# MoE dispatch and expert hidden layer: the fp16 high-part copies move from the Pool engine to the Scalar engine, with software-pipelined issue order

A Trainium2 kernel in raw Bass, reviewed for correctness before it was run.

## The reference

~~~python
import numpy as np
import jax
import jax.numpy as jnp
def _softmax(x, axis=-1):
    return jax.nn.softmax(x, axis=axis)
def _gelu(x):
    return jax.nn.gelu(x, approximate=True)
def _silu(x):
    return jax.nn.silu(x)
def _sigmoid(x):
    return jax.nn.sigmoid(x)
def _layernorm(x, axis=-1, eps=1e-05):
    m = jnp.mean(x, axis=axis, keepdims=True)
    v = jnp.var(x, axis=axis, keepdims=True)
    return (x - m) / jnp.sqrt(v + eps)
def _scatter_add(tgt, idx, src, axis=0):
    return tgt.at[idx].add(src)
def _segment_sum(src, seg, n):
    return jax.ops.segment_sum(src, seg, n)
kernel_name = 'mk_seq_preln_d1_jaxref_r4_4bebd8'
def setup_inputs(seed: int=0):
    np.random.seed(seed)
    _w = jnp.asarray
    def _L0_attn_setup():
        import jax, jax.numpy as jnp
        import numpy as np
        B, T, D, C = (8, 512, 256, 128)
        key = jax.random.key(seed)
        ks = jax.random.split(key, 16)
        s = 1.0 / np.sqrt(D)
        so = 1.0 / np.sqrt(C)
        return {'x': jax.random.normal(ks[0], (B, T, D), jnp.float32), 'Wq': jax.random.normal(ks[1], (D, C), jnp.float32) * s, 'bq': jax.random.normal(ks[2], (C,), jnp.float32) * 0.01, 'Wk': jax.random.normal(ks[3], (D, C), jnp.float32) * s, 'bk': jax.random.normal(ks[4], (C,), jnp.float32) * 0.01, 'Wv': jax.random.normal(ks[5], (D, C), jnp.float32) * s, 'bv': jax.random.normal(ks[6], (C,), jnp.float32) * 0.01, 'Wa': jax.random.normal(ks[7], (D, 1), jnp.float32) * s, 'ba': jax.random.normal(ks[8], (1,), jnp.float32) * 0.01, 'Wb': jax.random.normal(ks[9], (D, 1), jnp.float32) * s, 'bb': jax.random.normal(ks[10], (1,), jnp.float32) * 0.01, 'Wg': jax.random.normal(ks[11], (D, C), jnp.float32) * s, 'bg': jax.random.normal(ks[12], (C,), jnp.float32) * 0.01, 'Wo': jax.random.normal(ks[13], (C, D), jnp.float32) * so, 'bo': jax.random.normal(ks[14], (D,), jnp.float32) * 0.01}
    _L0_attn_in = _L0_attn_setup()
    def _L0_ffn_setup():
        import jax, jax.numpy as jnp
        import numpy as np
        EPS = 1e-12
        def rms_norm(t, gamma):
            n = jnp.maximum(jnp.linalg.norm(t, axis=-1, keepdims=True), EPS)
            scale = jnp.sqrt(jnp.asarray(t.shape[-1], t.dtype))
            return t / n * scale * gamma
        key = jax.random.key(seed)
        ks = jax.random.split(key, 4)
        b, s, d = (4, 1024, 256)
        e, t = (8, 128)
        hidden = 4 * d
        return {'x': jax.random.normal(ks[0], (b, s, d), dtype=jnp.float32), 'gamma_x': jnp.ones((d,), dtype=jnp.float32), 'gamma_slot': jnp.ones((d,), dtype=jnp.float32), 'slot_embeds': jax.random.normal(ks[1], (e, t, d), dtype=jnp.float32), 'w1': jax.random.normal(ks[2], (d, hidden), dtype=jnp.float32) * (1.0 / np.sqrt(d)), 'w2': jax.random.normal(ks[3], (hidden, d), dtype=jnp.float32) * (1.0 / np.sqrt(hidden))}
    _L0_ffn_in = _L0_ffn_setup()
    _d = {'L0_attn_x': _L0_attn_in['x'], 'L0_attn_Wq': _L0_attn_in['Wq'], 'L0_attn_bq': _L0_attn_in['bq'], 'L0_attn_Wk': _L0_attn_in['Wk'], 'L0_attn_bk': _L0_attn_in['bk'], 'L0_attn_Wv': _L0_attn_in['Wv'], 'L0_attn_bv': _L0_attn_in['bv'], 'L0_attn_Wa': _L0_attn_in['Wa'], 'L0_attn_ba': _L0_attn_in['ba'], 'L0_attn_Wb': _L0_attn_in['Wb'], 'L0_attn_bb': _L0_attn_in['bb'], 'L0_attn_Wg': _L0_attn_in['Wg'], 'L0_attn_bg': _L0_attn_in['bg'], 'L0_attn_Wo': _L0_attn_in['Wo'], 'L0_attn_bo': _L0_attn_in['bo'], 'L0_ffn_gamma_x': _L0_ffn_in['gamma_x'], 'L0_ffn_gamma_slot': _L0_ffn_in['gamma_slot'], 'L0_ffn_slot_embeds': _L0_ffn_in['slot_embeds'], 'L0_ffn_w1': _L0_ffn_in['w1'], 'L0_ffn_w2': _L0_ffn_in['w2']}
    _x0 = _d['L0_attn_x']
    _d['L0_attn_x'] = jax.random.normal(jax.random.fold_in(jax.random.key(seed), 1), (4, 2048, 256), dtype=_x0.dtype)
    del _x0
    return _d
def reference(L0_attn_x, L0_attn_Wq, L0_attn_bq, L0_attn_Wk, L0_attn_bk, L0_attn_Wv, L0_attn_bv, L0_attn_Wa, L0_attn_ba, L0_attn_Wb, L0_attn_bb, L0_attn_Wg, L0_attn_bg, L0_attn_Wo, L0_attn_bo, L0_ffn_gamma_x, L0_ffn_gamma_slot, L0_ffn_slot_embeds, L0_ffn_w1, L0_ffn_w2):
    def _L0_attn_ref(x, Wq, bq, Wk, bk, Wv, bv, Wa, ba, Wb, bb, Wg, bg, Wo, bo):
        import jax, jax.numpy as jnp
        import numpy as np
        B, T, D, C = (8, 512, 256, 128)
        Bn = x.shape[0]
        Cn = Wq.shape[1]
        q = x @ Wq + bq
        k = x @ Wk + bk
        v = x @ Wv + bv
        k = k / jnp.maximum(jnp.linalg.norm(k, axis=-1, keepdims=True), 1e-12)
        alpha = jax.nn.sigmoid(x @ Wa + ba)
        beta = jax.nn.sigmoid(x @ Wb + bb)
        gate = jax.nn.sigmoid(x @ Wg + bg)
        I = jnp.eye(Cn, dtype=x.dtype)
        def step(S, ins):
            q_t, k_t, v_t, a_t, b_t, g_t = ins
            kkT = k_t[:, :, None] * k_t[:, None, :]
            trans = a_t[:, :, None] * (I - b_t[:, :, None] * kkT)
            vkT = v_t[:, :, None] * k_t[:, None, :]
            S = jnp.einsum('bij,bjk->bik', S, trans) + b_t[:, :, None] * vkT
            o = jnp.einsum('bc,bcd->bd', q_t, S) * g_t
            return (S, o)
        tfirst = lambda a: jnp.swapaxes(a, 0, 1)
        S0 = jnp.zeros((Bn, Cn, Cn), x.dtype)
        _, o = jax.lax.scan(step, S0, (tfirst(q), tfirst(k), tfirst(v), tfirst(alpha), tfirst(beta), tfirst(gate)))
        y = jnp.swapaxes(o, 0, 1) @ Wo + bo
        return y
    def _L0_ffn_ref(x, gamma_x, gamma_slot, slot_embeds, w1, w2):
        import jax, jax.numpy as jnp
        import numpy as np
        EPS = 1e-12
        def rms_norm(t, gamma):
            n = jnp.maximum(jnp.linalg.norm(t, axis=-1, keepdims=True), EPS)
            scale = jnp.sqrt(jnp.asarray(t.shape[-1], t.dtype))
            return t / n * scale * gamma
        b, s, d = x.shape
        e, t, _ = slot_embeds.shape
        xn = rms_norm(x, gamma_x)
        se = rms_norm(slot_embeds, gamma_slot)
        logits = jnp.einsum('bsd,etd->bset', xn, se)
        dispatch = jax.nn.softmax(logits, axis=1)
        slots = jnp.einsum('bsd,bset->betd', xn, dispatch)
        h = jax.nn.gelu(slots @ w1, approximate=False)
        processed = h @ w2
        combine = jax.nn.softmax(logits.reshape(b, s, e * t), axis=-1)
        out = jnp.einsum('bnd,bsn->bsd', processed.reshape(b, e * t, d), combine)
        return out
    x = L0_attn_x
    x = x + _L0_attn_ref(_layernorm(x, axis=-1), L0_attn_Wq, L0_attn_bq, L0_attn_Wk, L0_attn_bk, L0_attn_Wv, L0_attn_bv, L0_attn_Wa, L0_attn_ba, L0_attn_Wb, L0_attn_bb, L0_attn_Wg, L0_attn_bg, L0_attn_Wo, L0_attn_bo)
    x = x + _L0_ffn_ref(_layernorm(x, axis=-1), L0_ffn_gamma_x, L0_ffn_gamma_slot, L0_ffn_slot_embeds, L0_ffn_w1, L0_ffn_w2)
    return x
_drawn_inputs = setup_inputs
def setup_inputs(seed=0):
    import zlib
    import numpy as np
    out = dict(_drawn_inputs(seed))
    spreads = {'L0_ffn_gamma_x': (1.0, 0.2), 'L0_ffn_gamma_slot': (1.0, 0.2)}
    factors = {'L0_attn_bq': 6.989,
     'L0_attn_bk': 6.917,
     'L0_attn_bv': 6.536,
     'L0_attn_bg': 8.0,
     'L0_attn_bo': 3.215}
    for name, (base, spread) in spreads.items():
        noise = np.random.default_rng([zlib.crc32(name.encode()), seed]).standard_normal(out[name].shape)
        drawn = base * np.exp(spread * noise) if base else spread * noise
        out[name] = jnp.asarray(drawn.astype(out[name].dtype))
    for name, factor in factors.items():
        out[name] = (out[name] * factor).astype(out[name].dtype)
    return out
~~~

## The kernel before

This version passed the check below.

Parts that the change does not touch are left out, as marked.

~~~python
import math
from contextlib import ExitStack
import concourse.bass as bass
import numpy as np
from concourse import mybir
F32 = mybir.dt.float32
F16 = mybir.dt.float16
ALU = mybir.AluOpType
ACT = mybir.ActivationFunctionType
AX = mybir.AxisListType
P = 128
B = 4
T = 2048
D = 256
C = 128
KD = D // P
NCH = T // P
NG = 2
GB = B // NG
NL = 7
KVW = 2 * C + 2
LN_EPS = 1e-5
RMS_GUARD = 1e-24 / D
NORM_EPS2 = 1e-24
C_ID, C_MASK = 0, P
CONSTW = P * (1 + NL)
# ... lines 27 to 34 left out
def attention(nc, io, x1_dram, X_dram, XT_dram):
    held = []
    with ExitStack() as ctx:
        def sb(name, shape, dt=F32):
            return ctx.enter_context(nc.sbuf_tensor(name, shape, dt))
        def per_group(name, shape, dt=F32):
            return [sb(f"{name}{g}", shape, dt) for g in range(NG)]
        def sem(name):
            held.append(ctx.enter_context(nc.semaphore("a_" + name)))
# ... lines 44 to 81 left out
        M = per_group("M", [P, GB, P])
        moff = per_group("moff", [P, NL, GB, P])
        Z = per_group("Z", [P, GB, P])
        ZT = per_group("ZT", [P, GB, P])
        P1T = per_group("P1T", [P, GB, P])
        X0 = per_group("X0", [P, GB, C])
        S = per_group("S", [P, GB, C])
        R = per_group("R", [P, GB, C])
        U = per_group("U", [P, GB, C])
        UT = per_group("UT", [P, GB, P])
        PT = per_group("PT", [P, GB, P])
        OT = per_group("OT", [P, GB, P])
# ... lines 94 to 102 left out
        XT = per_group("XT", [P, 2, KD, GB, P], F16)
        bank = [[ctx.enter_context(nc.psum_tensor(f"a_bank{g}{n}", [P, 512], F32)) for n in range(4)]
# ... lines 105 to 120 left out
        N_CONSTS = 13 * 16
# ... lines 122 to 124 left out
        def _(sp):
# ... lines 126 to 162 left out
            load(0, 1)
            with sp.Fori(0, NCH - 1) as i:
                n = sp.snap(i + 1)
                load(n, i + 2)
                store_parts(i, n)
            store_parts(NCH - 1, NCH)
        @block.gpsimd
        def _(pool):
# ... lines 171 to 178 left out
            for g in range(NG):
                pool.sem_inc(xres_ok[g], 1)
            with pool.Fori(0, NCH) as i:
                n = pool.snap(i + 1)
                for g in range(NG):
                    pool.wait_ge(mv_ok[g], n)
# ... lines 185 to 224 left out
        def _(dve):
# ... lines 226 to 234 left out
            dve.wait_ge(consts_in, N_CONSTS)
            with dve.Fori(0, NCH) as i:
                n = dve.snap(i + 1)
                for g in range(NG):
                    dve.wait_ge(x_in[g], 16 * n)
# ... lines 240 to 343 left out
        def _(act):
# ... lines 345 to 349 left out
            act.activation(table[:, :], zeros[:, 0:1], ACT.Sigmoid)
            with act.Fori(0, NCH) as i:
                n = act.snap(i + 1)
                for g in range(NG):
                    act.wait_ge(xnT_ps[g], n)
                    act.copy(xnT[g][:, :, :, :].rearrange("p k b t -> p (k b t)"), bank[g][0][:, :])\
                        .then_inc(xnT_ok[g], 1)
                for g in range(NG):
# ... lines 358 to 368 left out
                for g in range(NG):
                    act.wait_ge(kT_ps[g], n)
                    act.copy(kT[g][:, :, :], half(g, 1)).then_inc(kT_ok[g], 1)
                for l in range(1, NL):
                    for g in range(NG):
                        act.wait_ge(ZT_ps[g], (NL - 1) * i + l)
                        act.copy(ZT[g][:, :, :], half(g, 3)).then_inc(ZT_ok[g], 1)
                    for g in range(NG):
                        act.wait_ge(P1T_ps[g], (NL - 1) * i + l)
                        act.copy(P1T[g][:, :, :], half(g, 0)).then_inc(P1T_ok[g], 1)
                for g in range(NG):
                    act.wait_ge(U_ps[g], n)
# ... lines 381 to 384 left out
                for g in range(NG):
                    act.wait_ge(UT_ps[g], n)
                    act.copy(UT[g][:, :, :], half(g, 1)).then_inc(UT_ok[g], 1)
                for g in range(NG):
                    act.wait_ge(x1_ok[g], n + 1)
                    act.dma_start(x1_dram[g * GB:(g + 1) * GB, bass.ds(i * P, P), :].rearrange("b p d -> p b d"),
                                  x1[g][:, :, :]).then_inc(x1_out[g], 16)
                for g in range(NG):
                    act.wait_ge(xf_ok[g], n)
                    act.wait_ge(X_out[g], 48 * n)
                    act.copy(Xh[g][:, :, :], xf[g][:, :, :]).then_inc(Xh_ok[g], 1)
                for g in range(NG):
                    act.wait_ge(XT_ps[g], n)
                    act.copy(XT[g][:, :, :, :, :].rearrange("p s k b t -> p (s k b t)"),
                             bank[g][2][:, :].bitcast(F16)).then_inc(XT_ok[g], 1)
            for g in range(NG):
# ... lines 401 to 403 left out
        def _(pe):
            pe.wait_ge(consts_in, N_CONSTS)
            pe.wait_ge(dve_consts, 1)
            with pe.Fori(0, NCH) as i:
                n = pe.snap(i + 1)
                for g in range(NG):
                    pe.wait_ge(xn_ok[g], n + 1)
# ... lines 411 to 523 left out
        work.close()
        with nc.Block() as clearing:
            @clearing.gpsimd
            def _(pool):
                for s in held:
                    pool.sem_clear(s)
E_SLOTS = 1024
HID = 4 * D
NS = E_SLOTS // P
NT = T // P
HS = E_SLOTS // 2
QS = HS // P
NF = HID // P
XW = D + 1
XS = D + 2
WSCALE = 64.0
ESHIFT = 12 * math.log(2)
def moe(nc, io, x1_dram, X_dram, XT_dram, out):
    with ExitStack() as ctx:
        def sb(name, shape, dt=F32):
            return ctx.enter_context(nc.sbuf_tensor("m_" + name, shape, dt))
        def two(name, shape, dt=F32):
            return [sb(f"{name}{p}", shape, dt) for p in range(2)]
        def sem(name):
            return ctx.enter_context(nc.semaphore("m_" + name))
        def sems(name):
            return [sem(f"{name}{p}") for p in range(2)]
        ident = sb("ident", [P, P])
        ident16 = sb("ident16", [P, P], F16)
        zero16 = sb("zero16", [P, XW], F16)
        L = sb("L", [P, NT, E_SLOTS])
        X = sb("X", [P, 2, NT, XS], F16)
        XT = sb("XT", [P, 2 * KD, T], F16)
        seT = sb("seT", [P, 2, KD, E_SLOTS], F16)
        w1s = sb("w1s", [P, 2, KD, HID], F16)
        w2s = sb("w2s", [P, 2, NF, D], F16)
        gx = sb("gx", [P, D])
        gs = sb("gs", [P, D])
        gx_col = sb("gx_col", [P, KD])
        neg_half = sb("neg_half", [P, NS])
        table = sb("table", [P, 2])
        slots_in = L[:, 0:2, :].rearrange("p a n -> p (a n)").rearrange("p (e d) -> p e d", d=D)
        w1_in = L[:, 2:4, :].rearrange("p a n -> p (a n)").rearrange("p (k n) -> p k n", k=KD)
        w2_in = L[:, 4:6, :].rearrange("p a n -> p (a n)").rearrange("p (f n) -> p f n", f=NF)
        slots_n = L[:, 6:8, :].rearrange("p a n -> p (a n)").rearrange("p (e d) -> p e d", d=D)
        slots_g = L[:, 8:10, :].rearrange("p a n -> p (a n)").rearrange("p (e d) -> p e d", d=D)
        w1_g = L[:, 10:12, :].rearrange("p a n -> p (a n)").rearrange("p (k n) -> p k n", k=KD)
        junk = L[:, 12:14, :].rearrange("p a n -> p (a n)").rearrange("p (e d) -> p e d", d=D)
        gxs = sb("gxs", [P, D])
        sp_h = L[:, 14, :].bitcast(F16).rearrange("p (e d) -> p e d", d=D)
        sp_l = L[:, 15, :].bitcast(F16).rearrange("p (e d) -> p e d", d=D)
        sn2 = sb("sn2", [P, NS])
        sn2g = sb("sn2g", [P, NS])
        srn = sb("srn", [P, NS])
        rmax = sb("rmax", [P, NT])
        nrm = sb("nrm", [P, NT])
        cmax = sb("cmax", [P, E_SLOTS])
        mcol = sb("mcol", [P, NS])
        mcs = sb("mcs", [P, NS])
        Mb = sb("Mb", [P, E_SLOTS])
        Dm = two("Dm", [P, HS])
        E = two("E", [P, HS])
        Eh = two("Eh", [P, HS], F16)
        El = two("El", [P, HS], F16)
        rden = sb("rden", [P, QS])
        sl = sb("sl", [P, QS, D])
        sTh = sb("sTh", [P, KD, HS], F16)
        sTl = sb("sTl", [P, KD, HS], F16)
        hf = two("hf", [P, HS])
        hh = sb("hh", [P, NF, HS], F16)
        hl = sb("hl", [P, NF, HS], F16)
        Ph = sb("Ph", [P, NS, XS], F16)
        Pl = sb("Pl", [P, NS, XS], F16)
        Ec = two("Ec", [P, E_SLOTS])
        Th = two("Th", [P, E_SLOTS], F16)
        Tl = two("Tl", [P, E_SLOTS], F16)
        cden = two("cden", [P, 1])
        x1t = two("x1t", [P, D])
        o = two("o", [P, D])
        wide = [ctx.enter_context(nc.psum_tensor(f"m_wide{n}", [P, 1024], F32)) for n in range(4)]
        lg = tp = wide[0:2]
        acc = [wide[q // 2][:, 512 * (q % 2):512 * (q % 2) + XW] for q in range(QS)]
        up = [wide[3][:, 512 * p:512 * p + HS] for p in range(2)]
        down = [wide[2][:, 512 * p:512 * p + D] for p in range(2)]
        co = [wide[2][:, 512 * p:512 * p + XW] for p in range(2)]
        in_ok, pc, sq_ok, sn_g, srn_ok, sln_ok, slg_ok, slh_ok, sll_ok = map(sem, (
            "in_ok pool_consts sq_ok sn_g srn_ok sln_ok slg_ok slh_ok sll_ok").split())
        gxs_ok, w1g_ok, w1h_ok, w2h_ok, seT_ps, seT_ok, set_up = map(sem, (
            "gxs_ok w1g_ok w1h_ok w2h_ok seT_ps seT_ok set_up").split())
        X_in, XT_in, A_dve, rm_ok, cT_ps, mc_ok, mcs_ok, Mb_ps, Mb_ok = map(sem, (
            "X_in XT_in A_dve rm_ok cT_ps mc_ok mcs_ok Mb_ps Mb_ok").split())
        cm_ok = sem("cm_ok")
        acc_ps, rd_ok, sl_ok, sT_ps, sTh_ok, sTl_ok = map(sem, "acc_ps rd_ok sl_ok sT_ps sTh_ok sTl_ok".split())
        (lg_ps, L_ok, D_ok, E_ok, Eh_ok, El_ok, B_ps, up_ps, hf_ok, hh_ok, hl_ok, dn_ps, Ph_ok, Pl_ok,
         Ec_ok, tp_ps, Th_ok, Tl_ok, co_ps, cd_ok, o_ok, o_out, x1_in) = [sems(x) for x in (
             "lg_ps L_ok D_ok E_ok Eh_ok El_ok B_ps up_ps hf_ok hh_ok hl_ok dn_ps Ph_ok Pl_ok "
             "Ec_ok tp_ps Th_ok Tl_ok co_ps cd_ok o_ok o_out x1_in").split()]
        N_IN = 7 * 16
        HB = NT // 2
        parts3 = ((0, 0), (0, 1), (1, 0))
        block = ctx.enter_context(nc.Block())
        @block.sync
        def _(sp):
            def bcast(v, n):
                return v.rearrange("(a n) -> a n", a=1).broadcast_to([P, n])
            for dst, src in (
                (ident[:, :], io["const"][:, C_ID:C_ID + P]),
                (slots_in, io["L0_ffn_slot_embeds"].rearrange("e p d -> p e d")),
                (w1_in, io["L0_ffn_w1"].rearrange("(k p) n -> p k n", p=P)),
                (w2_in, io["L0_ffn_w2"].rearrange("(f p) n -> p f n", p=P)),
                (gx[:, :], bcast(io["L0_ffn_gamma_x"], D)),
                (gs[:, :], bcast(io["L0_ffn_gamma_slot"], D)),
                (gx_col[:, :], io["L0_ffn_gamma_x"].rearrange("(k p) -> p k", p=P)),
            ):
                sp.dma_start(dst, src, allow_slow_non_contiguous=True).then_inc(in_ok, 16)
            for p in range(2):
                sp.sem_inc(o_out[p], 16)
            with sp.Fori(0, B) as b:
                nb = sp.snap(b + 1)
                sp.wait_ge(cT_ps, nb)
                sp.dma_start(XT[:, :, :], XT_dram[:, :, b, :]).then_inc(XT_in, 16)
                done = sp.snap(sp.to_reg(2 * b + 1))
                sp.wait_ge(in_ok, N_IN)
                sp.wait_ge(acc_ps, done)
                with sp.Fori(0, NT) as j:
                    for s in range(2):
                        sp.dma_start(X[:, s, bass.ds(j, 1), 0:D].rearrange("q a d -> q (a d)"),
                                     X_dram[s, b, bass.ds(j * P, P), :]).then_inc(X_in, 16)
                with sp.Fori(0, HB) as h:
                    n = sp.snap(b * HB + h + 1)
                    for p in range(2):
                        sp.wait_ge(o_ok[p], n)
                        sp.dma_start(x1t[p][:, :], x1_dram[b, bass.ds(h * 2 * P + p * P, P), :])\
                            .then_inc(x1_in[p], 16)
                    for p in range(2):
                        sp.wait_ge(o_ok[p], n + 1)
                        sp.dma_start(out[b, bass.ds(h * 2 * P + p * P, P), :], o[p][:, :]).then_inc(o_out[p], 16)
            for p in range(2):
                sp.wait_ge(o_out[p], 16 * B * HB + 16)
        @block.gpsimd
        def _(pool):
            pool.memset(neg_half[:, :], -0.5)
            pool.memset(zero16[:, :], 0.0)
            for s in range(2):
                pool.memset(X[:, s, :, D:], 1.0 - s)
            pool.memset(Ph[:, :, D:], WSCALE)
            pool.memset(Pl[:, :, D:], 0.0).then_inc(pc, 1)
            pool.wait_ge(pc, 1)
            pool.wait_ge(sq_ok, 1)
            pool.tensor_scalar(sn2g[:, :], sn2[:, :], NORM_EPS2, None, ALU.max).then_inc(sn_g, 1)
            pool.wait_ge(sn_g, 1)
            pool.tensor_tensor(srn[:, :], sn2g[:, :], neg_half[:, :], ALU.pow).then_inc(srn_ok, 1)
            with pool.Fori(0, 2 * B) as s:
                with pool.Fori(0, HB) as h:
                    for p in range(2):
                        n = pool.snap(pool.to_reg(s * HB + h + 1))
                        pool.wait_ge(pc, 1)
                        pool.wait_ge(E_ok[p], n)
                        pool.wait_ge(B_ps[p], n)
                        pool.tensor_copy(Eh[p][:, :], E[p][:, :]).then_inc(Eh_ok[p], 1)
                for f in range(NF):
                    n = pool.snap(pool.to_reg(s * (NF // 2) + f // 2 + 1))
                    pool.wait_ge(pc, 1)
                    pool.wait_ge(hf_ok[f % 2], n)
                    pool.tensor_copy(hh[:, f, :], hf[f % 2][:, :]).then_inc(hh_ok[f % 2], 1)
        @block.vector
        def _(dve):
            dve.wait_ge(in_ok, N_IN)
            dve.tensor_copy(ident16[:, :], ident[:, :])
            dve.tensor_tensor(gxs[:, :], gx[:, :], gs[:, :], ALU.mult).then_inc(gxs_ok, 1)
            dve.wait_ge(srn_ok, 1)
            for e in range(NS):
                last = dve.tensor_scalar(slots_n[:, e, :], slots_in[:, e, :], srn[:, e:e + 1], math.sqrt(D),
                                         ALU.mult, ALU.mult)
            last.then_inc(sln_ok, 1)
            dve.wait_ge(sln_ok, 1)
            dve.wait_ge(gxs_ok, 1)
            dve.tensor_tensor(slots_g, slots_n, gxs[:, :].rearrange("p (a d) -> p a d", a=1).broadcast_to([P, NS, D]),
                              ALU.mult).then_inc(slg_ok, 1)
            dve.wait_ge(slg_ok, 1)
            dve.tensor_copy(sp_h, slots_g).then_inc(slh_ok, 1)
            dve.wait_ge(slh_ok, 1)
            dve.tensor_tensor(sp_l, slots_g, sp_h, ALU.subtract).then_inc(sll_ok, 1)
            for k in range(KD):
                last = dve.tensor_scalar(w1_g[:, k, :], w1_in[:, k, :], gx_col[:, k:k + 1], WSCALE,
                                         ALU.mult, ALU.mult)
            last.then_inc(w1g_ok, 1)
            dve.tensor_scalar(w2s[:, 0, :, :], w2_in, WSCALE, None, ALU.mult).then_inc(w2h_ok, 1)
            dve.wait_ge(w1g_ok, 1)
            dve.tensor_copy(w1s[:, 0, :, :], w1_g).then_inc(w1h_ok, 1)
            dve.wait_ge(w2h_ok, 1)
            dve.scalar_tensor_tensor(w2s[:, 1, :, :], w2_in, WSCALE, w2s[:, 0, :, :], ALU.mult, ALU.subtract)
            dve.wait_ge(w1h_ok, 1)
            dve.tensor_tensor(w1s[:, 1, :, :], w1_g, w1s[:, 0, :, :], ALU.subtract).then_inc(set_up, 1)
            for p in range(2):
                dve.sem_inc(El_ok[p], 1)
                dve.sem_inc(hl_ok[p], 1)
                dve.sem_inc(Pl_ok[p], 1)
                dve.sem_inc(Tl_ok[p], 1)
                dve.sem_inc(o_ok[p], 1)
            dve.sem_inc(sl_ok, 1)
            with dve.Fori(0, B) as b:
                nb = dve.snap(b + 1)
                dve.memset(cmax[:, :], -3.0e38).then_inc(cm_ok, 1)
                with dve.Fori(0, HB) as h:
                    m = dve.snap(b * HB + h)
                    for p in range(2):
                        dve.wait_ge(L_ok[p], m + 2)
                        dve.wait_ge(cm_ok, 2 * m + nb + p)
                        dve.tensor_tensor(cmax[:, :], cmax[:, :], L[:, bass.ds(2 * h + p, 1), :]
                                          .rearrange("q a n -> q (a n)"), ALU.max).then_inc(cm_ok, 1)
                        dve.tensor_reduce(rmax[:, bass.ds(2 * h + p, 1)], L[:, bass.ds(2 * h + p, 1), :]
                                          .rearrange("q a n -> q (a n)"), AX.X, ALU.max, negate=True)\
                            .then_inc(rm_ok, 1)
                dve.wait_ge(rm_ok, NT * nb)
                dve.tensor_scalar(nrm[:, :], rmax[:, :], ESHIFT, None, ALU.add).then_inc(A_dve, 1)
                dve.wait_ge(cT_ps, nb + 1)
                dve.tensor_reduce(mcol[:, :], wide[2][:, :].rearrange("q (e t) -> q e t", t=P), AX.X, ALU.max)\
                    .then_inc(mc_ok, 1)
                dve.wait_ge(mc_ok, nb)
                dve.tensor_scalar(mcs[:, :], mcol[:, :], ESHIFT, None, ALU.subtract).then_inc(mcs_ok, 1)
                with dve.Fori(0, 2) as v:
                    s = dve.snap(2 * b + v)
                    def shifted(h, p):
                        dve.wait_ge(El_ok[p], s * HB + h + 1)
                        dve.tensor_tensor(Dm[p][:, :],
                                          L[:, bass.ds(2 * h + p, 1), bass.ds(v * HS, HS)]
                                          .rearrange("q a n -> q (a n)"),
                                          Mb[:, bass.ds(v * HS, HS)], ALU.subtract).then_inc(D_ok[p], 1)
                    def low(h, p):
                        n = s * HB + h + 1
                        dve.wait_ge(Eh_ok[p], n)
                        dve.tensor_tensor(El[p][:, :], E[p][:, :], Eh[p][:, :], ALU.subtract).then_inc(El_ok[p], 1)
                    dve.wait_ge(Mb_ok, nb)
                    shifted(0, 0)
                    with dve.Fori(0, HB - 1) as h:
                        shifted(h, 1)
                        low(h, 0)
                        shifted(h + 1, 0)
                        low(h, 1)
                    shifted(HB - 1, 1)
                    low(HB - 1, 0)
                    low(HB - 1, 1)
                    dve.wait_ge(acc_ps, s + 2)
                    for q in range(QS):
                        last = dve.reciprocal(rden[:, q:q + 1], acc[q][:, D:D + 1])
                    last.then_inc(rd_ok, 1)
                    dve.wait_ge(rd_ok, s + 1)
                    for q in range(QS):
                        last = dve.tensor_scalar(sl[:, q, :], acc[q][:, 0:D], rden[:, q:q + 1], None, ALU.mult)
                    last.then_inc(sl_ok, 1)
                    dve.wait_ge(sTh_ok, s + 1)
                    dve.tensor_tensor(sTl[:, :, :].rearrange("q k n -> q (k n)"), wide[2][:, :],
                                      sTh[:, :, :].rearrange("q k n -> q (k n)"), ALU.subtract).then_inc(sTl_ok, 1)
                    for f in range(NF):
                        dve.wait_ge(hh_ok[f % 2], s * (NF // 2) + f // 2 + 1)
                        dve.tensor_tensor(hl[:, f, :], hf[f % 2][:, :], hh[:, f, :], ALU.subtract)\
                            .then_inc(hl_ok[f % 2], 1)
                    for q in range(QS):
                        dve.wait_ge(Ph_ok[q % 2], s * (QS // 2) + q // 2 + 1)
                        at = bass.ds(v * QS + q, 1)
                        dve.tensor_tensor(Pl[:, at, 0:D].rearrange("q a n -> q (a n)"), down[q % 2],
                                          Ph[:, at, 0:D].rearrange("q a n -> q (a n)"), ALU.subtract)\
                            .then_inc(Pl_ok[q % 2], 1)
                def low_weights(h, p):
                    n = b * HB + h + 1
                    dve.wait_ge(Th_ok[p], n)
                    dve.tensor_tensor(Tl[p][:, :], tp[p][:, :], Th[p][:, :], ALU.subtract).then_inc(Tl_ok[p], 1)
                def finish(h, p):
                    n = b * HB + h + 1
                    dve.wait_ge(co_ps[p], n)
                    dve.reciprocal(cden[p][:, :], co[p][:, D:D + 1]).then_inc(cd_ok[p], 1)
                    dve.wait_ge(cd_ok[p], n)
                    dve.wait_ge(x1_in[p], 16 * n)
                    dve.wait_ge(o_out[p], 16 * n)
                    dve.scalar_tensor_tensor(o[p][:, :], co[p][:, 0:D], cden[p][:, 0:1], x1t[p][:, :],
                                             ALU.mult, ALU.add).then_inc(o_ok[p], 1)
                low_weights(0, 0)
                with dve.Fori(0, HB - 1) as h:
                    low_weights(h, 1)
                    finish(h, 0)
                    low_weights(h + 1, 0)
                    finish(h, 1)
                low_weights(HB - 1, 1)
                finish(HB - 1, 0)
                finish(HB - 1, 1)
        @block.scalar
        def _(act):
            act.wait_ge(in_ok, N_IN)
            for e in range(NS):
                last = act.activation(junk[:, e, :], slots_in[:, e, :], ACT.Square, accum_out=sn2[:, e:e + 1])
            last.then_inc(sq_ok, 1)
            for e in range(NS):
                act.wait_ge(seT_ps, e + 1)
                act.copy(seT[:, :, :, e * P:(e + 1) * P].rearrange("q s k n -> q (s k) n"),
                         lg[e % 2][:, 0:256].bitcast(F16).rearrange("q (s n) -> q s n", n=P)).then_inc(seT_ok, 1)
            act.wait_ge(set_up, 1)
            act.wait_ge(seT_ok, NS)
            for p in range(2):
                act.sem_inc(L_ok[p], 1)
            with act.Fori(0, B) as b:
                nb = act.snap(b + 1)
                with act.Fori(0, HB) as h:
                    m = act.snap(b * HB + h + 1)
                    for p in range(2):
                        act.wait_ge(pc, 1)
                        act.wait_ge(lg_ps[p], m)
                        act.copy(L[:, bass.ds(2 * h + p, 1), :].rearrange("q a n -> q (a n)"), lg[p][:, :])\
                            .then_inc(L_ok[p], 1)
                act.wait_ge(Mb_ps, nb)
                act.copy(Mb[:, :], wide[3][:, :]).then_inc(Mb_ok, 1)
                with act.Fori(0, 2) as v:
                    s = act.snap(2 * b + v)
                    act.activation(table[:, 0:1], zero16[:, 0:1], ACT.Exp)
                    with act.Fori(0, HB) as h:
                        for p in range(2):
                            act.wait_ge(D_ok[p], s * HB + h + 1)
                            act.activation(E[p][:, :], Dm[p][:, :], ACT.Exp).then_inc(E_ok[p], 1)
                    act.wait_ge(sT_ps, s + 1)
                    act.copy(sTh[:, :, :].rearrange("q k n -> q (k n)"), wide[2][:, :]).then_inc(sTh_ok, 1)
                    for f in range(NF):
                        n = s * (NF // 2) + f // 2 + 1
                        act.wait_ge(up_ps[f % 2], n)
                        act.wait_ge(hl_ok[f % 2], n)
                        act.activation(hf[f % 2][:, :], up[f % 2], ACT.Gelu, scale=1.0 / WSCALE)\
                            .then_inc(hf_ok[f % 2], 1)
                    for q in range(QS):
                        act.wait_ge(pc, 1)
                        act.wait_ge(dn_ps[q % 2], s * (QS // 2) + q // 2 + 1)
                        act.copy(Ph[:, bass.ds(v * QS + q, 1), 0:D].rearrange("q a n -> q (a n)"), down[q % 2])\
                            .then_inc(Ph_ok[q % 2], 1)
                def weights(h, p):
                    n = act.snap(b * HB + h + 1)
                    act.wait_ge(pc, 1)
                    act.wait_ge(tp_ps[p], n)
                    act.activation(Ec[p][:, :], L[:, bass.ds(2 * h + p, 1), :].rearrange("q a n -> q (a n)"),
                                   ACT.Exp, bias=nrm[:, bass.ds(2 * h + p, 1)]).then_inc(Ec_ok[p], 1)
                def high(h, p):
                    n = b * HB + h + 1
                    act.wait_ge(tp_ps[p], n + 1)
                    act.copy(Th[p][:, :], tp[p][:, :]).then_inc(Th_ok[p], 1)
                act.wait_ge(A_dve, nb)
                act.activation(table[:, 1:2], zero16[:, 0:1], ACT.Exp)
                weights(0, 0)
                with act.Fori(0, HB - 1) as h:
                    weights(h, 1)
                    high(h, 0)
                    weights(h + 1, 0)
                    high(h, 1)
                weights(HB - 1, 1)
                high(HB - 1, 0)
                high(HB - 1, 1)
        @block.tensor
        def _(pe):
            pe.wait_ge(pc, 1)
            pe.wait_ge(sll_ok, 1)
            for e in range(NS):
                if e >= 2:
                    pe.wait_ge(seT_ok, e - 1)
                half16 = lg[e % 2][:, 0:256].bitcast(F16)
                for s, part in enumerate((sp_h, sp_l)):
                    for k in range(KD):
                        at = (s * KD + k) * P
                        last = pe.transpose(half16[:, at:at + P], part[:, e, k * P:(k + 1) * P], ident16[:, :])
                last.then_inc(seT_ps, 1)
            pe.wait_ge(seT_ok, NS)
            pe.wait_ge(set_up, 1)
            for p in range(2):
                pe.sem_inc(B_ps[p], 1)
                pe.sem_inc(tp_ps[p], 1)
            pe.sem_inc(cT_ps, 1)
            pe.sem_inc(acc_ps, 1)
            with pe.Fori(0, B) as b:
                nb = pe.snap(b + 1)
                pe.wait_ge(XT_in, 16 * nb)
                turned = pe.snap(pe.to_reg(HB * b + 1))
                pe.wait_ge(pc, 1)
                for p in range(2):
                    pe.wait_ge(Tl_ok[p], turned)
                with pe.Fori(0, HB) as h:
                    m = pe.snap(b * HB + h + 1)
                    for p in range(2):
                        pe.wait_ge(L_ok[p], m)
                        for j in range(2):
                            c = 0
                            for k in range(KD):
                                for sx, ss in parts3:
                                    last = pe.matmul(lg[p][:, j * 512:(j + 1) * 512],
                                                     XT[:, sx * KD + k, bass.ds(h * 2 * P + p * P, P)],
                                                     seT[:, ss, k, j * 512:(j + 1) * 512],
                                                     start=(c == 0), stop=(c == 3 * KD - 1))
                                    c += 1
                        last.then_inc(lg_ps[p], 1)
                pe.wait_ge(cm_ok, (NT + 1) * nb)
                for p in range(2):
                    pe.wait_ge(o_ok[p], HB * b + 1)
                for e in range(NS):
                    last = pe.transpose(wide[2][:, e * P:(e + 1) * P], cmax[:, e * P:(e + 1) * P], ident[:, :])
                last.then_inc(cT_ps, 1)
                pe.wait_ge(mcs_ok, nb)
                for e in range(NS):
                    last = pe.transpose(wide[3][:, e * P:(e + 1) * P], mcs[:, e:e + 1].broadcast_to([P, P]),
                                        ident[:, :])
                last.then_inc(Mb_ps, 1)
                arrived = pe.snap(pe.to_reg(32 * NT * nb))
                pe.wait_ge(pc, 1)
                pe.wait_ge(X_in, arrived)
                with pe.Fori(0, 2) as v:
                    s = pe.snap(2 * b + v)
                    pe.wait_ge(sl_ok, s + 1)
                    for p in range(2):
                        pe.wait_ge(L_ok[p], HB * nb + 1)
                    for q in range(QS):
                        pe.matmul(acc[q], zero16[:, 0:P], zero16[:, :], start=True, stop=False)
                    with pe.Fori(0, HB) as h:
                        for p in range(2):
                            n = s * HB + h + 1
                            pe.wait_ge(El_ok[p], n + 1)
                            j = 2 * h + p
                            for q in range(QS):
                                qs = slice(q * P, (q + 1) * P)
                                for e, sx in ((Eh, 0), (Eh, 1), (El, 0)):
                                    last = pe.matmul(acc[q], e[p][:, qs],
                                                     X[:, sx, bass.ds(j, 1), 0:XW].rearrange("q a n -> q (a n)"),
                                                     start=False, stop=False)
                            last.then_inc(B_ps[p], 1)
                    for q in range(QS):
                        last = pe.matmul(acc[q], zero16[:, 0:P], zero16[:, :], start=False, stop=True)
                    last.then_inc(acc_ps, 1)
                    pe.wait_ge(sl_ok, s + 2)
                    pe.wait_ge(Pl_ok[1], s * (QS // 2) + 1)
                    for k in range(KD):
                        for q in range(QS):
                            last = pe.transpose(wide[2][:, (k * QS + q) * P:(k * QS + q + 1) * P],
                                                sl[:, q, k * P:(k + 1) * P], ident[:, :])
                    last.then_inc(sT_ps, 1)
                    pe.wait_ge(sTl_ok, s + 1)
                    sT = (sTh, sTl)
                    for f in range(NF):
                        if f >= 2:
                            pe.wait_ge(hf_ok[f % 2], s * (NF // 2) + f // 2)
                        c = 0
                        for k in range(KD):
                            for sw, ss in parts3:
                                last = pe.matmul(up[f % 2], w1s[:, sw, k, f * P:(f + 1) * P], sT[ss][:, k, :],
                                                 start=(c == 0), stop=(c == 3 * KD - 1))
                                c += 1
                        last.then_inc(up_ps[f % 2], 1)
                    for p in range(2):
                        pe.wait_ge(hl_ok[p], (s + 1) * (NF // 2) + 1)
                    hT = (hh, hl)
                    for q in range(QS):
                        if q >= 2:
                            pe.wait_ge(Pl_ok[q % 2], s * (QS // 2) + q // 2 + 1)
                        c = 0
                        for f in range(NF):
                            for sh, sw in parts3:
                                last = pe.matmul(down[q % 2], hT[sh][:, f, q * P:(q + 1) * P], w2s[:, sw, f, :],
                                                 start=(c == 0), stop=(c == 3 * NF - 1))
                                c += 1
                        last.then_inc(dn_ps[q % 2], 1)
                def turn(h, p):
# ... lines 986 to 1005 left out
                turn(0, 0)
                with pe.Fori(0, HB - 1) as h:
                    turn(h, 1)
                    combine(h, 0)
# ... lines 1010 to 1014 left out
def build(nc, io, out):
    with ExitStack() as ctx:
        x1_dram = nc.dram_tensor("x1_dram", (B, T, D), F32, kind="Internal").ap()
        X_dram = nc.dram_tensor("X_dram", (2, B, T, D), F16, kind="Internal").ap()
        XT_dram = nc.dram_tensor("XT_dram", (P, 2 * KD, B, T), F16, kind="Internal").ap()
        attention(nc, io, x1_dram, X_dram, XT_dram)
        moe(nc, io, x1_dram, X_dram, XT_dram, out)
_INS = ["L0_attn_x", "L0_attn_Wq", "L0_attn_bq", "L0_attn_Wk", "L0_attn_bk", "L0_attn_Wv", "L0_attn_bv",
        "L0_attn_Wa", "L0_attn_ba", "L0_attn_Wb", "L0_attn_bb", "L0_attn_Wg", "L0_attn_bg", "L0_attn_Wo",
        "L0_attn_bo", "L0_ffn_gamma_x", "L0_ffn_gamma_slot", "L0_ffn_slot_embeds", "L0_ffn_w1", "L0_ffn_w2"]
def kernel(**inputs):
# ... lines 1026 to 1031 left out
    for name in _INS + ["const"]:
        a = _np.ascontiguousarray(constants() if name == "const" else inputs[name])
        arrays[f"in_{name}_dram"] = a
        io[name] = nc.dram_tensor(f"in_{name}_dram", a.shape, _mybir.dt.from_np(a.dtype), kind="ExternalInput").ap()
    out = nc.dram_tensor("out_0_dram", (B, T, D), F32, kind="ExternalOutput").ap()
# ... lines 1037 to 1040 left out
~~~

## The change

The high halves of the split-fp16 operands, `Eh` for the dispatch weights and `hh` for the GELU output, used to be rounded by Pool in its own loop. The change has the Scalar engine, which produces `E` and `hf`, make those copies itself, so Pool stops after the set-up. To keep the Scalar engine from stalling on its own result, each copy is issued one step behind: the next exponential or GELU goes first, then the copy of the previous one. The semaphores and their counts stay as they were, so the Vector and Tensor engines are unchanged.

~~~diff
--- before.py
+++ after.py
@@ -672,21 +672,8 @@
             pool.wait_ge(sq_ok, 1)
             pool.tensor_scalar(sn2g[:, :], sn2[:, :], NORM_EPS2, None, ALU.max).then_inc(sn_g, 1)
             pool.wait_ge(sn_g, 1)
             pool.tensor_tensor(srn[:, :], sn2g[:, :], neg_half[:, :], ALU.pow).then_inc(srn_ok, 1)
-            with pool.Fori(0, 2 * B) as s:
-                with pool.Fori(0, HB) as h:
-                    for p in range(2):
-                        n = pool.snap(pool.to_reg(s * HB + h + 1))
-                        pool.wait_ge(pc, 1)
-                        pool.wait_ge(E_ok[p], n)
-                        pool.wait_ge(B_ps[p], n)
-                        pool.tensor_copy(Eh[p][:, :], E[p][:, :]).then_inc(Eh_ok[p], 1)
-                for f in range(NF):
-                    n = pool.snap(pool.to_reg(s * (NF // 2) + f // 2 + 1))
-                    pool.wait_ge(pc, 1)
-                    pool.wait_ge(hf_ok[f % 2], n)
-                    pool.tensor_copy(hh[:, f, :], hf[f % 2][:, :]).then_inc(hh_ok[f % 2], 1)
         @block.vector
         def _(dve):
             dve.wait_ge(in_ok, N_IN)
             dve.tensor_copy(ident16[:, :], ident[:, :])
@@ -834,20 +821,39 @@
                 act.copy(Mb[:, :], wide[3][:, :]).then_inc(Mb_ok, 1)
                 with act.Fori(0, 2) as v:
                     s = act.snap(2 * b + v)
                     act.activation(table[:, 0:1], zero16[:, 0:1], ACT.Exp)
-                    with act.Fori(0, HB) as h:
-                        for p in range(2):
-                            act.wait_ge(D_ok[p], s * HB + h + 1)
-                            act.activation(E[p][:, :], Dm[p][:, :], ACT.Exp).then_inc(E_ok[p], 1)
+                    def exps(h, p):
+                        act.wait_ge(D_ok[p], s * HB + h + 1)
+                        act.activation(E[p][:, :], Dm[p][:, :], ACT.Exp).then_inc(E_ok[p], 1)
+                    def high_exps(h, p):
+                        n = s * HB + h + 1
+                        act.wait_ge(E_ok[p], n)
+                        act.wait_ge(B_ps[p], n)
+                        act.copy(Eh[p][:, :], E[p][:, :]).then_inc(Eh_ok[p], 1)
+                    exps(0, 0)
+                    with act.Fori(0, HB - 1) as h:
+                        exps(h, 1)
+                        high_exps(h, 0)
+                        exps(h + 1, 0)
+                        high_exps(h, 1)
+                    exps(HB - 1, 1)
+                    high_exps(HB - 1, 0)
+                    high_exps(HB - 1, 1)
                     act.wait_ge(sT_ps, s + 1)
                     act.copy(sTh[:, :, :].rearrange("q k n -> q (k n)"), wide[2][:, :]).then_inc(sTh_ok, 1)
-                    for f in range(NF):
+                    def hidden(f):
                         n = s * (NF // 2) + f // 2 + 1
                         act.wait_ge(up_ps[f % 2], n)
                         act.wait_ge(hl_ok[f % 2], n)
                         act.activation(hf[f % 2][:, :], up[f % 2], ACT.Gelu, scale=1.0 / WSCALE)\
                             .then_inc(hf_ok[f % 2], 1)
+                    hidden(0)
+                    for f in range(NF):
+                        if f + 1 < NF:
+                            hidden(f + 1)
+                        act.wait_ge(hf_ok[f % 2], s * (NF // 2) + f // 2 + 1)
+                        act.copy(hh[:, f, :], hf[f % 2][:, :]).then_inc(hh_ok[f % 2], 1)
                     for q in range(QS):
                         act.wait_ge(pc, 1)
                         act.wait_ge(dn_ps[q % 2], s * (QS // 2) + q // 2 + 1)
                         act.copy(Ph[:, bass.ds(v * QS + q, 1), 0:D].rearrange("q a n -> q (a n)"), down[q % 2])\
~~~

## The check

The check is the build for the chip, then a run in the instruction-level simulator with its race detector on. The run must end, and the outputs must be finite and agree with the reference within bounds. The ways it can end:

A. it passes
B. a data race: two accesses to the same memory (SBUF, PSUM or DRAM) that nothing orders, a PSUM bank conflict among them
C. a semaphore race: a wait that different increments can meet, or an increment or clear that is not ordered with a wait and can change what the wait sees
D. deadlock or hang: instructions wait on each other for ever, whether the build finds the cycle, the simulator stops, or the run times out
E. NaN or inf turns up in an output or on the way
F. wrong values: finite, but they differ from the reference by more than the check allows
G. a read of memory that was never written or still holds another tile's data, or an access out of bounds
H. the build refuses the kernel: no space, an operand or instruction that the hardware rules do not allow, or a check of the builder such as low-precision accumulation
I. the chip stops the program with an error

## The review, before the run

The main risk is order. ACT now runs two interleaved roles in one in-order queue, so a producer stuck behind a consumer could close a cycle. `HB` = 8, `NF` = 8, `QS` = 4.

**Dispatch loop, deadlock.**
- ACT runs `exps(0,0)`, then per trip `exps(h,1)`, `high_exps(h,0)`, `exps(h+1,0)`, `high_exps(h,1)`.
- DVE runs `shifted(0,0)`, then `shifted(h,1)`, `low(h,0)`, `shifted(h+1,0)`, `low(h,1)`.
- `exps(h,1)` needs `shifted(h,1)`, which precedes `low(h,0)`.
- `exps(h+1,0)` needs `shifted(h+1,0)`, which needs `low(h,0)`. That needs `high_exps(h,0)`, already issued on ACT.
- `low(h,1)` needs `high_exps(h,1)`, and the `shifted(h+1,0)` behind it is earlier on DVE.
- `high_exps(h,p)` waits `B_ps[p]` >= s*8+h+1. PE seeds 1 and adds one per step, so only step h-1 is needed. That step rests on `low(h-1,p)`, already past.
- At s=0, h=0 the seed suffices. At s=1, h=0 the value needed is 9 = 1+8.
- The tail drains in the same order. The cycle does not close.

**Dispatch buffers.**
- `E[p]` read after write on ACT: `act.wait_ge(E_ok[p], n)` covers it, with exactly n increments issued by then.
- `E[p]` overwrite: `exps(h+1,p)` waits `D_ok[p]`, from a `shifted` that waited for `low(h,p)`, which waited `Eh_ok[p]`. Both readers are done.
- `Dm[p]` overwrite: the same chain; `Eh_ok` follows the wait for `E_ok`.
- `Eh[p]` overwrite: `B_ps[p]` >= n means PE finished the previous step, and PE had waited for `El_ok`, so DVE's read is done too.
- `El[p]` overwrite: DVE inherits the `B_ps` wait through `Eh_ok`, as it did through Pool.
- Increments per s: 8 each on `E_ok[p]` and `Eh_ok[p]`, matching the waits. The python ends of the loop cover h = 0..7 for both parities.

**Hidden layer.**
- `hidden(f+1)` waits `hl_ok` for `hl(f-1)`, which needs the `hh` copy f-1, issued in the preceding trip.
- With s=0: `hidden(0)` and `hidden(1)` pass on the seeded 1. `hidden(2)` needs `hl_ok[0]` >= 2, from `hl(0)` after copy 0. PE's `up` for f=2 needs `hf_ok[0]` >= 1, already there.
- f=7 skips `hidden(8)` and copies. Eight GELUs and eight copies are four per parity, and s=1 starts at 5 = 1+4.
- `hf[f%2]`: the copy waits `hf_ok`. The next GELU on that slot waits for `hl(f)`, which waited `hh_ok`.
- `hh[:, f, :]` across s: `hidden` waits `up_ps`, later in PE order than the old `down` matmuls, and ACT has also waited on every `dn_ps`. `hl` inherits this through `hh_ok`.

**PSUM.** The moved copies are SBUF to SBUF. `up[0]` and `up[1]` are separate 2 KiB banks of `wide[3]`, so reading one while PE fills the other is safe. Handshakes on `wide[2]` are unchanged.

**Pool.** Its remaining work ends with `srn_ok`, which DVE waits for. The dropped `pool.wait_ge(pc, 1)` waits guarded nothing that ACT now touches.

**Build and numerics.** `act.copy` from fp32 to fp16 SBUF is already used for `Th`. Register-expression waits inside `Fori` are used by the old `exps` and by DVE, including `h + 1`. Copy needs no table switch: the Trainium skill's page on ScalarE activation LUTs says cheap functions such as copy are in every set. The low part is computed from the stored high part, so a rounding difference would be absorbed.

**Least trusted place.** `high_exps(h, 1)` sits behind `exps(h + 1, 0)`, making ACT wait on DVE between two copies DVE wants. The trace above closes it because DVE issues `shifted(h + 1, 0)` before `low(h, 1)`.

Chances: A 91%, B 3%, C 1%, D 2%, E 0.5%, F 1%, G 0.5%, H 1%, I 0%.

Forecast: A

## The result

The version passed the check.

## Which parts matter

Each of these was run through the same check:

- the change without its part at lines 676 to 688 (from `with pool.Fori(0, 2 * B) as s:`) of the kernel before: failed with a data race ("RaceCondition: Single-core race (core 0) / WRITE(m_Eh0) without proper synchronization with prior op WRITE(m_Eh0) which is Activation instruction #838, but this WRITE is only synchronized with Activation instructions through #836. / Prior Instruction I-1685 : ACT TensorCopy wait:S[m_B_ps0]>=R[Activation_tmp_1679] out=[dt.float16@m_Eh0_set:[[512, 128], [1, 512]]] in=[dt.float32@m_E0_set:[[512, 128], [1, 512]]]  update:S[m_Eh_ok0]++1")
- the change without its part at lines 850 to 850 (from `for q in range(QS):`) of the kernel before: deadlocked ("DeadlockException: Deadlock detected! / simulate(): machine quiescent with 31 timeline(s) still parked — deadlock: /   core 0 I-1121: parked on SemWait { wait: SyncWait { sync_type: semaphore, id: 183, ant_name: Some("m_o_ok0"), wait_mode: sem_ge_reg, wait_value: None, wait_reg: Some("SP_tmp_1118") }, receive_overhead_ns: 0 }")

## Why

**One writer per buffer.** `Eh[p]` and `hh[:, f, :]` were written by Pool. They are now written only by `act.copy(Eh[p][:, :], E[p][:, :])` and `act.copy(hh[:, f, :], hf[f % 2][:, :])`.

The first run with a part left out kept the Pool loop and failed with a data race on `WRITE(m_Eh0)`. The message names the prior write as the ACT copy and does not name the later one. With the loop kept, the only other writer of `Eh[0]` is `pool.tensor_copy(Eh[p][:, :], E[p][:, :])`. Both copies wait on the same `E_ok[p]` and `B_ps[p]` values, and nothing orders one after the other. Both would also increment `Eh_ok[p]`, giving sixteen increments per `s` where `low` counts eight.

**The hidden-layer calls.** The second run kept `def hidden(f)` but dropped the `hidden(0)` call and the loop after it. Nothing then raises `hf_ok` or `hh_ok`. In code order:
- DVE reaches `dve.wait_ge(hh_ok[f % 2], ...)` at f=0, ahead of `finish`.
- PE reaches `pe.wait_ge(hf_ok[f % 2], ...)` at f=2, ahead of `last.then_inc(dn_ps[q % 2], 1)`.
- ACT goes on to its wait on `dn_ps[q % 2]`.

The printed wait is SP's, on `m_o_ok0`. It is downstream: `o_ok` rises past its seed only in `finish`, behind DVE's stalled wait. This is a missing producer, not a cycle.

**ACT's order in the dispatch loop.** `exps(h + 1, 0)` needs `D_ok[0]` from `shifted(h + 1, 0)`. That waits on `El_ok[0]` from `low(h, 0)`, which waits on `Eh_ok[0]` from `high_exps(h, 0)`. ACT issues `high_exps(h, 0)` first, so the chain ends. With those two calls swapped at h=0, ACT would wait for `D_ok[0]` >= 2. `shifted(1, 0)` would wait for `El_ok[0]` >= 2 (seed 1 plus `low(0, 0)`), and `low(0, 0)` would wait for a copy queued behind ACT's wait. That is a cycle (not run).

**ACT's order in the hidden layer.** `hidden(f + 1)` waits for `hl(f - 1)`, whose copy was issued one trip earlier. With a lookahead of two, `hidden(2)` placed before copy 0 would need `hl_ok[0]` >= 2. Only `hl(0)` supplies that, and `hl(0)` needs copy 0, so it would deadlock (not run).

**Reuse of the buffers.**
- `act.wait_ge(E_ok[p], n)` orders the copy after ACT's own exponential.
- `act.wait_ge(B_ps[p], n)` holds the new `Eh[p]` until PE has finished the previous step. PE had first waited for `El_ok[p]`, so DVE's read is over too. Dropping this wait would let ACT overwrite operands that PE still reads (not run).
- For `hh` across `s`, ACT has waited on every `dn_ps` before it starts the next `s`.

**Counts.** The edges around `act.Fori(0, HB - 1)` make eight exponentials and eight copies per parity and per `s`. The seed on `B_ps[p]` covers the first copy: at s=1, h=0 the wait is 9 = 1 + 8. The hidden layer makes four per parity, so s=1 starts at 5 = 1 + 4.

**Not settled.** Neither run isolates the interleaving or any single wait; those arguments rest on the code and on the pass. Whether ACT's self-waits are needed for the check is not run. No timing is shown.

## On a chip

The pass covers the simulator's ordering model and numerics, and nothing shown ran on a chip. The Trainium skill's page on VectorE perf modes warns that dense completion increments from several engines can deadlock on trn2, and this kernel increments a semaphore at almost every step on ACT, DVE and PE. Whether that matters here, and whether ACT's fp16 rounding matches Pool's bit for bit, nothing shown settles; the code subtracts the stored high part, so a rounding difference should land in `El` or `hl`.

## The review in hindsight

The forecast was right. The deciding step was following ACT's single queue against DVE's and placing each producer: `exps(h+1,0)` needs `low(h,0)`, "That needs `high_exps(h,0)`, already issued on ACT." The same method, with the seeds written in as numbers, closed the hidden layer.

The review did not say outright that deleting the Pool loop is a correctness condition of the change. It counted "8 each on `E_ok[p]` and `Eh_ok[p]`", which for `Eh_ok[p]` holds only with one copier. The run that kept the loop shows the consequence: two unordered writes of `m_Eh0`.

The place it trusted least, `high_exps(h, 1)` behind `exps(h + 1, 0)`, was argued from DVE's order, in which `shifted(h + 1, 0)` precedes `low(h, 1)`. The pass agrees with that argument, but no run isolates it.

## What to carry to other kernels

When work moves from one engine to another, confirm that the old engine's copy of it is gone: two engines waiting on the same semaphore values are not ordered against each other by those waits, as the race on `m_Eh0` shows. When a loop body is turned into a helper function, check that the helper is called for every index; without the `hidden` calls and the copies beside them the machine stopped, and the wait that was printed was on `m_o_ok0`, far from the missing producer. When a producer and a consumer now share one in-order queue, write out that queue and those of the engines it exchanges semaphores with, and check that no wait depends, through any of them, on something queued behind that wait.
